# A change to a kernel

A Trainium2 kernel in Tile for eight cores. Each change is traced through the code before it is run; then its result is given, and at the end why.

## The reference

~~~python
import numpy as np
import jax
import jax.numpy as jnp
def _softmax(x, axis=-1):
    return jax.nn.softmax(x, axis=axis)
def _gelu(x):
    return jax.nn.gelu(x, approximate=True)
def _silu(x):
    return jax.nn.silu(x)
def _sigmoid(x):
    return jax.nn.sigmoid(x)
def _layernorm(x, axis=-1, eps=1e-05):
    m = jnp.mean(x, axis=axis, keepdims=True)
    v = jnp.var(x, axis=axis, keepdims=True)
    return (x - m) / jnp.sqrt(v + eps)
def _scatter_add(tgt, idx, src, axis=0):
    return tgt.at[idx].add(src)
def _segment_sum(src, seg, n):
    return jax.ops.segment_sum(src, seg, n)
kernel_name = 'mk_seq_preln_d1_jaxref_r4_71f852'
def setup_float32(seed: int=0):
    np.random.seed(seed)
    _w = jnp.asarray
    def _L0_attn_setup():
        import jax, jax.numpy as jnp
        import numpy as np
        D_MODEL = 256
        N_HEADS = 16
        D_K = D_MODEL // N_HEADS
        SEQ = 1024
        BATCH = 2
        LOCAL_WINDOW = 128
        SCALE = 1.0 / float(np.sqrt(D_K))
        INIT = 1.0 / float(np.sqrt(D_MODEL))
        def _local_mask(seq_len: int) -> jnp.ndarray:
            i = jnp.arange(seq_len)[:, None]
            j = jnp.arange(seq_len)[None, :]
            return (j <= i) & (j >= i - LOCAL_WINDOW)
        key = jax.random.key(0)
        ks = jax.random.split(key, 9)
        mk = lambda k: jax.random.normal(k, (D_MODEL, D_MODEL), dtype=jnp.float32) * INIT
        return {'x': jax.random.normal(ks[0], (BATCH, SEQ, D_MODEL), dtype=jnp.float32), 'Wq': mk(ks[1]), 'bq': jnp.zeros((D_MODEL,), jnp.float32), 'Wk': mk(ks[2]), 'bk': jnp.zeros((D_MODEL,), jnp.float32), 'Wv': mk(ks[3]), 'bv': jnp.zeros((D_MODEL,), jnp.float32), 'Wo': mk(ks[4]), 'bo': jnp.zeros((D_MODEL,), jnp.float32)}
    _L0_attn_in = _L0_attn_setup()
    def _L0_ffn_setup():
        import jax, jax.numpy as jnp
        import numpy as np
        key = jax.random.key(0)
        kx, kw = jax.random.split(key)
        x = jax.random.normal(kx, (32, 1024, 256), dtype=jnp.float32)
        weight = jax.random.normal(kw, (256, 256), dtype=jnp.float32) * 0.01
        return {'x': x, 'weight': weight}
    _L0_ffn_in = _L0_ffn_setup()
    _d = {'L0_attn_x': _L0_attn_in['x'], 'L0_attn_Wq': _L0_attn_in['Wq'], 'L0_attn_bq': _L0_attn_in['bq'], 'L0_attn_Wk': _L0_attn_in['Wk'], 'L0_attn_bk': _L0_attn_in['bk'], 'L0_attn_Wv': _L0_attn_in['Wv'], 'L0_attn_bv': _L0_attn_in['bv'], 'L0_attn_Wo': _L0_attn_in['Wo'], 'L0_attn_bo': _L0_attn_in['bo'], 'L0_ffn_weight': _L0_ffn_in['weight']}
    _x0 = _d['L0_attn_x']
    _d['L0_attn_x'] = jax.random.normal(jax.random.fold_in(jax.random.key(0), 1), (8, 1024, 256), dtype=_x0.dtype)
    del _x0
    return _d
def reference_float32(L0_attn_x, L0_attn_Wq, L0_attn_bq, L0_attn_Wk, L0_attn_bk, L0_attn_Wv, L0_attn_bv, L0_attn_Wo, L0_attn_bo, L0_ffn_weight):
    def _L0_attn_ref(x, Wq, bq, Wk, bk, Wv, bv, Wo, bo):
        import jax, jax.numpy as jnp
        import numpy as np
        D_MODEL = 256
        N_HEADS = 16
        D_K = D_MODEL // N_HEADS
        SEQ = 1024
        BATCH = 2
        LOCAL_WINDOW = 128
        SCALE = 1.0 / float(np.sqrt(D_K))
        INIT = 1.0 / float(np.sqrt(D_MODEL))
        def _local_mask(seq_len: int) -> jnp.ndarray:
            i = jnp.arange(seq_len)[:, None]
            j = jnp.arange(seq_len)[None, :]
            return (j <= i) & (j >= i - LOCAL_WINDOW)
        B, S, _ = x.shape
        q = (x @ Wq.T + bq).reshape(B, S, N_HEADS, D_K)
        k = (x @ Wk.T + bk).reshape(B, S, N_HEADS, D_K)
        v = (x @ Wv.T + bv).reshape(B, S, N_HEADS, D_K)
        scores = jnp.einsum('bqhd,bkhd->bhqk', q, k) * SCALE
        mask = _local_mask(S)[None, None]
        scores = jnp.where(mask, scores, jnp.float32(-10000.0))
        attn = jax.nn.softmax(scores, axis=-1) + jnp.float32(1e-09)
        ctx = jnp.einsum('bhqk,bkhd->bqhd', attn, v).reshape(B, S, D_MODEL)
        return ctx @ Wo.T + bo
    def _L0_ffn_ref(x, weight):
        import jax, jax.numpy as jnp
        import numpy as np
        b_weight = jnp.sign(weight)
        return jnp.einsum('bsi,oi->bso', x, b_weight)
    x = L0_attn_x
    x = x + _L0_attn_ref(_layernorm(x, axis=-1), L0_attn_Wq, L0_attn_bq, L0_attn_Wk, L0_attn_bk, L0_attn_Wv, L0_attn_bv, L0_attn_Wo, L0_attn_bo)
    x = x + _L0_ffn_ref(_layernorm(x, axis=-1), L0_ffn_weight)
    return x
_drawn_inputs = setup_float32
def setup_float32(seed=0):
    import zlib
    import numpy as np
    out = dict(_drawn_inputs(seed))
    spreads = {'L0_attn_bq': (0.0, 0.539),
     'L0_attn_bk': (0.0, 0.8),
     'L0_attn_bv': (0.0, 0.1),
     'L0_attn_bo': (0.0, 0.1)}
    factors = {}
    for name, (base, spread) in spreads.items():
        noise = np.random.default_rng([zlib.crc32(name.encode()), seed]).standard_normal(out[name].shape)
        drawn = base * np.exp(spread * noise) if base else spread * noise
        out[name] = jnp.asarray(drawn.astype(out[name].dtype))
    for name, factor in factors.items():
        out[name] = (out[name] * factor).astype(out[name].dtype)
    return out
def setup_inputs():
    return {k: jnp.asarray(v).astype(jnp.bfloat16) for k, v in setup_float32(0).items()}
def reference(**inputs):
    out = reference_float32(**{k: v.astype(jnp.float32) for k, v in inputs.items()})
    return jax.tree.map(lambda v: v.astype(jnp.bfloat16), out)
~~~

## The kernel

This version passes the check below.

~~~python
import contextlib
from concourse import mybir, bass
import concourse.tile as tile
from concourse.libnrt import (
    TRN2_NUM_CORES_PER_NODE,
    PhysicalAddress,
    get_dma_mask_from_physical,
    logical_to_physical_core_id,
)
from concourse.kernels.custom_comms.operand import DstId, remote_transfer
F32 = mybir.dt.float32
BF16 = mybir.dt.bfloat16
ALU = mybir.AluOpType
ACTF = mybir.ActivationFunctionType
AX = mybir.AxisListType
PS = bass.MemoryType.PSUM
S = 1024
D = 256
H = 16
NT = 8
EPS_LN = 1e-5
EPS_ATT = 1e-9
SCALE = 0.25
CHUNKS = [(0, 2), (2, 2), (4, 2), (6, 1), (7, 1)]
LAG = 3
R_MIN = 1e25
R_MAX = 1e25
NWARM = 12
NHOT = 1
SWITCH = 2
HOT = {0: 1, 1: 1, 2: 3, 3: 3, 4: 3}
def input_shard_spec():
    return {"L0_attn_x": (("core_a", "core_b", "hbm"), None, None)}
def kernel(tc, ins, outs):
    nc = tc.nc
    x = ins["L0_attn_x"]
    out = outs[0]
    pid = nc.sync.partition_id()
    with (
        tc.sbuf_pool(name="const", bufs=1) as cp,
        tc.sbuf_pool(name="work", bufs=2) as wp,
        tc.tile_pool(name="ps_s", bufs=2, space=PS) as ps_s,
        tc.tile_pool(name="ps_c", bufs=2, space=PS) as ps_c,
        tc.tile_pool(name="ps_m", bufs=2, space=PS) as ps_m,
    ):
        x_sb = cp.tile([128, NT, D], BF16, name="x_sb")
        xr = x[0].rearrange("(t p) d -> p t d", p=128)
        wsrc = {"q": "L0_attn_Wq", "k": "L0_attn_Wk", "v": "L0_attn_Wv", "o": "L0_attn_Wo", "f": "L0_ffn_weight"}
        w_sb = {n: cp.tile([128, 2, D], BF16, name=f"w{n}_sb") for n in wsrc}
        def loadw(eng, n):
            eng.dma_start(out=w_sb[n][:], in_=ins[wsrc[n]].rearrange("(c p) i -> p c i", p=128))
        junk = cp.tile([128, 256], BF16, name="junk")
        nc.vector.memset(junk[:], 0.0)
        brows = {n: cp.tile([128, D], BF16, name=f"b{n}row") for n in "qkv"}
        for n in "kqv":
            nc.vector.memset(brows[n][:], 0.0)
        bo = cp.tile([2, D], BF16, name="bo")
        def loadb(n):
            nc.sync.dma_start(out=brows[n][0:1], in_=ins[f"L0_attn_b{n}"].rearrange("(o d) -> o d", o=1))
        nc.sync.dma_start(out=x_sb[:, 0:2], in_=xr[:, 0:2])
        loadw(nc.scalar, "q")
        loadw(nc.scalar, "k")
        nc.sync.dma_start(out=x_sb[:, 2:4], in_=xr[:, 2:4])
        loadb("q")
        loadb("k")
        loadw(nc.sync, "v")
        nc.sync.dma_start(out=x_sb[:, 4:8], in_=xr[:, 4:8])
        loadw(nc.sync, "o")
        loadb("v")
        nc.sync.dma_start(out=bo[:], in_=ins["L0_attn_bo"].rearrange("(o d) -> o d", o=1).broadcast_to([2, D]))
        loadw(nc.sync, "f")
        prs = [cp.tile([128, 2, 2, 256], BF16, name=f"pr{i}") for i in range(6)]
        prl = [cp.tile([128, 2, 2, 2, 128], BF16, name=f"prl{i}") for i in range(2)]
        nc.scalar.preload_act_table_set("natural_log_exp_and_others")
        eps_c = cp.tile([128, 1], F32, name="eps_c")
        nc.vector.memset(eps_c[:], EPS_LN)
        ident = cp.tile([128, 128], BF16, name="ident")
        nc.gpsimd.memset(ident[:], 1.0)
        nc.gpsimd.affine_select(out=ident[:], in_=ident[:], pattern=[[-1, 128]], compare_op=ALU.is_equal,
                                fill=0.0, base=0, channel_multiplier=1)
        hm = cp.tile([128, 2], F32, name="hm")
        nc.vector.memset(hm[:, 0:1], 0.0)
        for r in range(4):
            nc.vector.memset(hm[32 * r:32 * r + 16, 0:1], 1.0)
        nc.vector.tensor_scalar(out=hm[:, 1:2], in0=hm[:, 0:1], scalar1=-1.0, scalar2=1.0, op0=ALU.mult, op1=ALU.add)
        ones_r = cp.tile([128, 256], BF16, name="ones_r")
        nc.vector.memset(ones_r[:], 1.0)
        nsel = cp.tile([2, 1], F32, name="nsel")
        nc.vector.memset(nsel[:], -1.0)
        nc.vector.memset(nsel[0:1, :], 0.0)
        ones_c = cp.tile([128, 1], BF16, name="ones_c")
        nc.vector.memset(ones_c[:], 1.0)
        xn = cp.tile([128, NT, D], BF16, name="xn")
        xnT = cp.tile([128, 2, S], BF16, name="xnT")
        st = cp.tile([128, NT, 6], F32, name="st1")
        mv = cp.tile([128, NT, 2], F32, name="mv1")
        rs = cp.tile([128, NT], F32, name="rs1")
        def ln_stats(src, t0, n, st, mv):
            for t in range(t0, t0 + n):
                nc.vector.bn_stats(out=st[:, t], in_=src(t))
                nc.vector.bn_aggr(out=mv[:, t], in_=st[:, t])
        def ln_rstd(t0, n, mv, rs):
            lg = wp.tile([128, n], F32, name="lg", tag=f"lg{n}")
            nc.scalar.activation(out=lg[:], in_=mv[:, t0:t0 + n, 1], func=ACTF.Ln, bias=eps_c[:], scale=1.0)
            nc.scalar.activation(out=rs[:, t0:t0 + n], in_=lg[:], func=ACTF.Exp, scale=-0.5)
        def ln_norm(src, dst, t, mv, rs):
            nc.vector.tensor_scalar(out=dst(t), in0=src(t), scalar1=mv[:, t, 0:1], scalar2=rs[:, t:t + 1],
                                    op0=ALU.subtract, op1=ALU.mult)
        xs_ = lambda t: x_sb[:, t]
        xn_ = lambda t: xn[:, t]
        wT = {}
        w_src = dict(w_sb)
        def make_wT(n, eng=None):
            t = cp.tile([128, 2, D], BF16, name=f"w{n}T")
            p = ps_m.tile([128, 2, D], BF16, name="pmb", tag="pm")
            for ic in range(2):
                for oc in range(2):
                    nc.tensor.transpose(p[:, ic, oc * 128:(oc + 1) * 128],
                                        w_src[n][:, oc, ic * 128:(ic + 1) * 128], ident[:])
            if eng is None:
                nc.scalar.copy(out=t[:], in_=p[:])
            else:
                eng.tensor_copy(t[:], p[:])
            wT[n] = t
        qT = cp.tile([128, 2, S], BF16, name="qT")
        kraw = cp.tile([128, 4, 2, 256], BF16, name="kraw")
        kTz = cp.tile([128, 2, 16, 2, 64], BF16, name="kTz")
        vbd = cp.tile([128, 16, 8, 34], BF16, name="vbd")
        bcolb = cp.tile([128, 2], BF16, name="bcolb")
        def ph_stats(p):
            ln_stats(xs_, 2 * p, 2, st, mv)
        def ph_rstd(p):
            ln_rstd(2 * p, 2, mv, rs)
        def ph_norm(p):
            for t in (2 * p, 2 * p + 1):
                ln_norm(xs_, xn_, t, mv, rs)
        def ph_T(p):
            ps = ps_m.tile([128, 2, D], BF16, name="pmb", tag="pm")
            for t in (2 * p, 2 * p + 1):
                for ic in range(2):
                    nc.tensor.transpose(ps[:, ic, (t - 2 * p) * 128:(t - 2 * p + 1) * 128],
                                        xn[:, t, ic * 128:(ic + 1) * 128], ident[:])
            nc.scalar.copy(out=xnT[:, :, p * 256:(p + 1) * 256], in_=ps[:])
        def proj(n, p):
            ps = ps_m.tile([128, 2, 256], F32, name="pm", tag="pm")
            for oc in range(2):
                for ic in range(2):
                    nc.tensor.matmul(ps[:, oc], wT[n][:, ic, oc * 128:(oc + 1) * 128],
                                     xnT[:, ic, p * 256:(p + 1) * 256], start=ic == 0, stop=False)
                nc.tensor.matmul(ps[:, oc], brows[n][:, oc * 128:(oc + 1) * 128], ones_r[:],
                                 start=False, stop=True)
            return ps
        def ph_q(p):
            nc.scalar.copy(out=qT[:, :, p * 256:(p + 1) * 256], in_=proj("q", p)[:])
        def ph_k(p):
            nc.scalar.copy(out=kraw[:, p], in_=proj("k", p)[:])
        def ph_kmask(p):
            for s in range(2):
                nc.vector.tensor_scalar(out=kTz[:, :, 4 * p:4 * p + 4, s, :],
                                        in0=kraw[:, p].rearrange("p o (k c) -> p o k c", c=64),
                                        scalar1=hm[:, s:s + 1], scalar2=None, op0=ALU.mult)
        def ph_v(p):
            ps = ps_m.tile([128, 4, 128], F32, name="pm", tag="pm")
            for kk in range(4):
                kap = 4 * p + kk
                for ic in range(2):
                    for s in range(2):
                        rhs = wT["v"][:, ic].rearrange("p (a s d) -> p a s d", s=2, d=16)[:, :, s, :]
                        nc.tensor.matmul(ps[64 * s:64 * s + 64, kk].rearrange("p (a d) -> p a d", d=16),
                                         xnT[:, ic, kap * 64:kap * 64 + 64], rhs, start=ic == 0, stop=ic == 1,
                                         skip_group_check=True)
            pv_ = ps[:].rearrange("p k (a d) -> p k a d", d=16)
            for s in range(2):
                dst = vbd[64 * s:64 * s + 64, 4 * p:4 * p + 4, :, 17 * s:17 * s + 16]
                if p >= 2:
                    nc.scalar.copy(out=dst, in_=pv_[64 * s:64 * s + 64])
                else:
                    nc.vector.tensor_copy(dst, pv_[64 * s:64 * s + 64])
        stack = contextlib.ExitStack()
        stack.enter_context(tc.manual_schedule(engines={mybir.EngineType.PE, mybir.EngineType.DVE,
                                                        mybir.EngineType.Activation, mybir.EngineType.Pool}))
        hot = ps_s.tile([128, 2, 512], F32, name="sc", tag="sc")
        for i in range(NWARM):
            nc.tensor.matmul(hot[:, i % 2, 0:256], junk[:, 0:128], junk[:], start=True, stop=True)
        tri = cp.tile([128, 2, 128], BF16, name="tri")
        msk = cp.tile([128, 2, 64], BF16, name="msk")
        ph_stats(0)
        ph_rstd(0)
        make_wT("q")
        make_wT("k")
        def fill(n):
            for i in range(n):
                nc.tensor.matmul(hot[:, i % 2, 0:256], junk[:, 0:128], junk[:], start=True, stop=True)
        nc.gpsimd.memset(tri[:], 1.0)
        nc.gpsimd.affine_select(out=tri[:, 0], in_=tri[:, 0], pattern=[[1, 128]], compare_op=ALU.is_ge,
                                fill=0.0, base=0, channel_multiplier=-1)
        nc.gpsimd.affine_select(out=tri[:, 1], in_=tri[:, 1], pattern=[[-1, 128]], compare_op=ALU.is_ge,
                                fill=0.0, base=0, channel_multiplier=1)
        for i, pr in enumerate(prs):
            z = 192 if i % 2 == 0 else 0
            nc.gpsimd.memset(pr[:, :, :, z:z + 64], 0.0)
        def vbd_blank(p):
            ks = slice(4 * p, 4 * p + 4)
            nc.gpsimd.memset(vbd[:, ks], 0.0)
            nc.gpsimd.memset(vbd[0:64, ks, :, 16:17], 1.0)
            nc.gpsimd.memset(vbd[64:128, ks, :, 33:34], 1.0)
        vbd_blank(0)
        vbd_blank(1)
        fill(4)
        ph_norm(0)
        ph_stats(1)
        ph_T(0)
        ph_rstd(1)
        fill(5)
        ph_k(0)
        ph_norm(1)
        ph_q(0)
        ph_kmask(0)
        ph_T(1)
        fill(3)
        for s in range(2):
            nc.vector.tensor_copy(msk[64 * s:64 * s + 64], tri[64 * s:64 * s + 64, :, 64 * s:64 * s + 64])
        pcs = {}
        started = set()
        rden = cp.tile([128, NT, H], F32, name="rden")
        def get_pc(j):
            if j not in pcs:
                pcs[j] = ps_c.tile([128, 512], F32, name="pc", tag="pc")
            return pcs[j]
        NG = 4 * (NT - 1) + 2
        def group(g):
            return (g // 4, g % 4 // 2, g % 2) if g < 4 * (NT - 1) else (NT - 1, g - 4 * (NT - 1), None)
        def scores(g, sc):
            t, rp, b = group(g)
            if b is not None:
                us = [(o, 2 * t + b, 192 * o, 192) for o in range(2)]
            else:
                us = [(o, 2 * t, 128 * o, 128) for o in range(2)] + [(o, 2 * t + 1, 256 + 64 * o, 64) for o in range(2)]
            for (o, kap, off, w) in us:
                for i in range(2):
                    r = 2 * rp + i
                    nc.tensor.matmul(sc[:, i, off:off + w],
                                     kTz[32 * r:32 * r + 32, o, kap].rearrange("p s c -> p (s c)"),
                                     qT[32 * r:32 * r + 32, o, 64 * kap:64 * kap + w], start=True, stop=True)
        def mask(eng, ap, which, n):
            eng.tensor_tensor(out=ap, in0=ap, in1=msk[:, which].unsqueeze(1).broadcast_to([128, n, 64]), op=ALU.mult)
        def exp(g, sc):
            t, rp, b = group(g)
            if b is not None:
                z = 64 * b
                nc.scalar.activation(out=prs[g % len(prs)][:, :, :, z:z + 192],
                                     in_=sc[:, :, 0:384].rearrange("p i (o c) -> p i o c", o=2),
                                     func=ACTF.Exp, scale=SCALE * 0.3)
            else:
                nc.scalar.activation(out=prl[rp][:, :, 0], in_=sc[:, :, 0:256].rearrange("p i (o c) -> p i o c", o=2),
                                     func=ACTF.Exp, scale=SCALE * 0.3)
                nc.scalar.activation(out=prl[rp][:, :, 1, :, 64:128],
                                     in_=sc[:, :, 256:384].rearrange("p i (o c) -> p i o c", o=2),
                                     func=ACTF.Exp, scale=SCALE * 0.3)
        def mask_strips(g):
            t, rp, b = group(g)
            if b is not None:
                z = 64 * b
                v4 = prs[g % len(prs)][:].rearrange("p i o c -> p (i o) c")
                mask(nc.vector, v4[:, :, z:z + 64], 0, 4)
                mask(nc.gpsimd, v4[:, :, z + 128:z + 192], 1, 4)
            else:
                for kp in range(2):
                    a = prl[rp][:, :, kp, :, 64 * kp:64 * kp + 64]
                    nc.vector.tensor_tensor(out=a, in0=a, in1=msk[:, 0].unsqueeze(1).unsqueeze(1)
                                            .broadcast_to([128, 2, 2, 64]), op=ALU.mult)
        def pv(g, d):
            t, rp, b = group(g)
            def mm(j, lhsT, kap, p):
                nc.tensor.matmul(get_pc(j)[:, 34 * p:34 * p + 34], lhsT, vbd[:, kap, p],
                                 start=j not in started, stop=True, skip_group_check=True)
                started.add(j)
            if b is not None:
                for i in range(2):
                    for o in range(2):
                        mm(t + d, prs[g % len(prs)][:, i, o, 128 * d:128 * d + 128], 2 * t + b, 4 * o + 2 * rp + i)
            elif d == 0:
                for kp in range(2):
                    for i in range(2):
                        for o in range(2):
                            mm(t, prl[rp][:, i, kp, o], 2 * t + kp, 4 * o + 2 * rp + i)
        def keep_warm(j):
            nc.tensor.matmul(get_pc(j)[:, 272:512], junk[:, 0:128], junk[:, 0:240], start=j not in started, stop=True,
                             skip_group_check=True)
        y = cp.tile([128, NT, D], BF16, name="y")
        zn = cp.tile([128, NT, D], BF16, name="zn")
        st2 = cp.tile([128, NT, 6], F32, name="st2")
        mv2 = cp.tile([128, NT, 2], F32, name="mv2")
        rs2 = cp.tile([128, NT], F32, name="rs2")
        obs = [cp.tile([128, n, D], BF16, name=f"ob{c}") for c, (j0, n) in enumerate(CHUNKS)]
        evs = [cp.tile([128, 8, n, D], BF16, name=f"every{c}") for c, (j0, n) in enumerate(CHUNKS)]
        chunk_of = {j0 + i: (c, i) for c, (j0, n) in enumerate(CHUNKS) for i in range(n)}
        cns = {}
        okt = cp.tile([128, 2, NT * H], F32, name="okt")
        okc = cp.tile([128, 1], F32, name="okc")
        ones_f = cp.tile([128, 1], F32, name="ones_f")
        nc.gpsimd.memset(ones_f[:], 1.0)
        bad = cp.tile([1, 1], F32, name="bad")
        allbad = cp.tile([1, 8, 1], F32, name="allbad")
        redo_f = cp.tile([1, 1], F32, name="redo_f")
        redo_i = cp.tile([1, 1], mybir.dt.int32, name="redo_i")
        madd = cp.tile([128, 4, 64], F32, name="madd")
        def check_range():
            rv = rden[:].rearrange("p t h -> p (t h)")
            nc.vector.tensor_scalar(out=okt[:, 0], in0=rv, scalar1=R_MIN, scalar2=None, op0=ALU.is_ge)
            nc.vector.scalar_tensor_tensor(out=okt[:, 1], in0=rv, scalar=R_MAX, in1=okt[:, 0],
                                           op0=ALU.is_le, op1=ALU.mult)
            nc.vector.tensor_reduce(out=okc[:], in_=okt[:, 1], axis=AX.X, op=ALU.add)
            p = ps_m.tile([128, 512], F32, name="pm", tag="pm")
            nc.tensor.matmul(p[0:1, 0:1], okc[:], ones_f[:], start=True, stop=True)
            nc.vector.tensor_scalar(out=bad[:], in0=p[0:1, 0:1], scalar1=-1.0, scalar2=float(128 * NT * H),
                                    op0=ALU.mult, op1=ALU.add)
        def attention_with_max():
            nc.gpsimd.memset(madd[:], 0.0)
            mf = madd[:].rearrange("p k c -> p (k c)")
            nc.gpsimd.affine_select(out=mf, in_=mf, pattern=[[1, 256]], compare_op=ALU.is_ge, fill=-1e30,
                                    base=0, channel_multiplier=-1)
            nc.gpsimd.affine_select(out=mf, in_=mf, pattern=[[-1, 256]], compare_op=ALU.is_ge, fill=-1e30,
                                    base=128, channel_multiplier=1)
            for j in range(NT):
                k0 = 0 if j else 2
                nk = 4 - k0
                kap = 2 * (j - 1) + k0
                pc = ps_c.tile([128, 512], F32, name="pc", tag="pc")
                pcs[j] = pc
                for p in range(8):
                    o, r = p // 4, p % 4
                    sc = ps_s.tile([128, 2, 512], F32, name="sc", tag="sc")
                    nc.tensor.matmul(sc[:, 0, 0:nk * 128], qT[32 * r:32 * r + 32, o, 128 * j:128 * j + 128],
                                     kTz[32 * r:32 * r + 32, o, kap:kap + nk].rearrange("p k s c -> p (k s c)"),
                                     start=True, stop=True)
                    sm = wp.tile([128, 4, 2, 64], F32, name="sm", tag="sm")
                    mx = wp.tile([128, 2], F32, name="mx", tag="mx")
                    scv = sc[:, 0, 0:nk * 128].rearrange("p (k s c) -> p k s c", s=2, c=64)
                    for s in range(2):
                        nc.vector.scalar_tensor_tensor(out=sm[:, 0:nk, s], in0=scv[:, :, s], scalar=SCALE,
                                                       in1=madd[:, k0:4], op0=ALU.mult, op1=ALU.add)
                        nc.vector.tensor_reduce(out=mx[:, s:s + 1], in_=sm[:, 0:nk, s], axis=AX.XY, op=ALU.max)
                    nm = wp.tile([128, 2], F32, name="nm", tag="nm")
                    nc.vector.tensor_scalar(out=nm[:], in0=mx[:], scalar1=-1.0, scalar2=None, op0=ALU.mult)
                    pq = wp.tile([128, 4, 2, 64], BF16, name="pq", tag="pq")
                    for s in range(2):
                        nc.scalar.activation(out=pq[:, 0:nk, s], in_=sm[:, 0:nk, s], func=ACTF.Exp,
                                             bias=nm[:, s:s + 1], scale=1.0)
                    pt = ps_m.tile([128, 4, 128], BF16, name="pmb", tag="pm")
                    for k in range(nk):
                        nc.tensor.transpose(pt[:, k], pq[:, k].rearrange("p s c -> p (s c)"), ident[:])
                    pts = wp.tile([128, 4, 128], BF16, name="pts", tag="pts")
                    nc.vector.tensor_copy(pts[:, 0:nk], pt[:, 0:nk])
                    for k in range(nk):
                        nc.tensor.matmul(pc[:, 34 * p:34 * p + 34], pts[:, k], vbd[:, kap + k, p],
                                         start=p == 0 and k == 0, stop=True, skip_group_check=True)
                for f in (tail_a1, tail_a2, tail_b, tail_b2, tail_c1, tail_c2, tail_d):
                    f(j)
        brow2 = cp.tile([128, D], BF16, name="brow2")
        nc.vector.memset(brow2[:], 0.0)
        def tail_a1(j):
            pc = pcs[j][:, 0:272].rearrange("p (h e) -> p h e", e=17)
            nc.vector.reciprocal(out=rden[:, j], in_=pc[:, :, 16])
            cn = wp.tile([128, H, 16], BF16, name="cn", tag="cn")
            nc.vector.tensor_tensor(out=cn[:], in0=pc[:, :, 0:16],
                                    in1=rden[:, j].unsqueeze(2).broadcast_to([128, H, 16]), op=ALU.mult)
            cns[j] = cn
        def tail_a2(j):
            cn = cns[j]
            p = ps_m.tile([128, 2, 128], BF16, name="pmb", tag="pm")
            cnf = cn[:].rearrange("p h d -> p (h d)")
            for ic in range(2):
                nc.tensor.transpose(p[:, ic], cnf[:, ic * 128:(ic + 1) * 128], ident[:])
            cT = wp.tile([128, 2, 128], BF16, name="cT", tag="cT", bufs=4)
            nc.vector.tensor_copy(cT[:], p[:])
            cns[j] = cT
        def tail_b(j):
            cT = cns[j]
            p = ps_m.tile([128, 256], F32, name="pm", tag="pm")
            nc.tensor.matmul(p[:], ones_r[:, 0:128], brow2[:], start=True, stop=False)
            for ic in range(2):
                nc.tensor.matmul(p[:], cT[:, ic], wT["o"][:, ic], start=False, stop=False)
            nc.tensor.matmul(p[:], ident[:], x_sb[:, j], start=False, stop=True)
            ln_stats(lambda t: p[:], j, 1, st2, mv2)
            cns[j] = p
        def tail_b2(j):
            ln_rstd(j, 1, mv2, rs2)
            nc.scalar.copy(out=y[:, j], in_=cns[j][:])
        def tail_c1(j):
            ln_norm(lambda t: y[:, t], lambda t: zn[:, t], j, mv2, rs2)
        def tail_c2(j):
            p = ps_m.tile([128, 2, 128], BF16, name="pmb", tag="pm")
            for ic in range(2):
                nc.tensor.transpose(p[:, ic], zn[:, j, ic * 128:(ic + 1) * 128], ident[:])
            zT = wp.tile([128, 2, 128], BF16, name="zT", tag="zT")
            nc.vector.tensor_copy(zT[:], p[:])
            cns[j] = zT
        def tail_d(j):
            zT = cns.pop(j)
            p = ps_m.tile([128, 256], F32, name="pm", tag="pm")
            nc.tensor.matmul(p[:], ident[:], y[:, j], start=True, stop=False)
            for ic in range(2):
                nc.tensor.matmul(p[:], zT[:, ic], wT["f"][:, ic], start=False, stop=ic == 1)
            c, i = chunk_of[j]
            nc.vector.tensor_copy(obs[c][:, i], p[:])
        def signs():
            a = cp.tile([128, 2, D], BF16, name="wf_s")
            b = cp.tile([128, 2, D], BF16, name="wf_n")
            nc.vector.tensor_scalar(out=a[:], in0=w_sb["f"][:], scalar1=0.0, scalar2=None, op0=ALU.is_gt)
            nc.vector.tensor_scalar(out=b[:], in0=w_sb["f"][:], scalar1=0.0, scalar2=None, op0=ALU.is_lt)
            nc.vector.tensor_tensor(out=a[:], in0=a[:], in1=b[:], op=ALU.subtract)
            w_src["f"] = a
        sx = cp.tile([128, 2], BF16, name="sx")
        sv = cp.tile([128, 2], BF16, name="sv")
        svf = cp.tile([128, 2], F32, name="svf")
        brow = cp.tile([2, D], F32, name="brow")
        brow_h = cp.tile([2, D], BF16, name="brow_h")
        def bias_1():
            p = ps_m.tile([128, 512], F32, name="pm", tag="pm")
            for ic in range(2):
                for t in range(NT):
                    nc.tensor.matmul(p[:, ic:ic + 1], xn[:, t, ic * 128:(ic + 1) * 128], ones_c[:],
                                     start=t == 0, stop=t == NT - 1)
            nc.vector.tensor_copy(sx[:], p[:, 0:2])
        def bias_2():
            p = ps_m.tile([128, 512], F32, name="pm", tag="pm")
            for oc in range(2):
                for ic in range(2):
                    nc.tensor.matmul(p[:, oc:oc + 1], wT["v"][:, ic, oc * 128:(oc + 1) * 128], sx[:, ic:ic + 1],
                                     start=ic == 0, stop=ic == 1)
                nc.tensor.matmul(p[:, 2 + oc:3 + oc], brows["v"][:, oc * 128:(oc + 1) * 128], ones_r[:, 0:1],
                                 start=True, stop=True)
            nc.vector.tensor_copy(bcolb[:], p[:, 2:4])
            nc.vector.scalar_tensor_tensor(out=svf[:], in0=bcolb[:], scalar=float(S), in1=p[:, 0:2],
                                           op0=ALU.mult, op1=ALU.add)
            nc.vector.tensor_scalar(out=sv[:], in0=svf[:], scalar1=EPS_ATT, scalar2=None, op0=ALU.mult)
        def bias_3():
            p = ps_m.tile([128, 512], F32, name="pm", tag="pm")
            for i, (col, c) in enumerate([(bcolb, 0), (bcolb, 1), (sv, 0), (sv, 1)]):
                nc.tensor.matmul(p[0:2, 0:D], col[:, c:c + 1].broadcast_to([128, 2]), wT["o"][:, c, :],
                                 start=i == 0, stop=i == 3)
            nc.vector.tensor_tensor(out=brow[:], in0=p[0:2, 0:D], in1=bo[:], op=ALU.add)
            nc.vector.tensor_copy(brow_h[:], brow[:])
            nc.vector.scalar_tensor_tensor(out=brow2[0:2], in0=brow_h[:], scalar=nsel[:], in1=brow[:],
                                           op0=ALU.mult, op1=ALU.add)
        extra = {i: [] for i in range(80)}
        def prl_blank():
            for pr in prl:
                nc.gpsimd.memset(pr[:, :, 1, :, 0:64], 0.0)
        for slot, fs in {
            0: [lambda: make_wT("v", nc.vector), lambda: ph_k(1), lambda: ph_stats(2)],
            1: [lambda: ph_v(0), lambda: ph_q(1), lambda: ph_kmask(1), lambda: ph_stats(3)],
            2: [lambda: ph_rstd(2)],
            3: [lambda: ph_rstd(3)],
            4: [lambda: ph_norm(2)],
            5: [lambda: ph_norm(3), lambda: vbd_blank(2)],
            6: [lambda: ph_T(2), lambda: ph_v(1)],
            8: [lambda: ph_k(2)],
            9: [lambda: ph_kmask(2), lambda: ph_q(2), lambda: vbd_blank(3)],
            10: [lambda: ph_T(3), lambda: make_wT("o")],
            11: [bias_1],
            12: [lambda: ph_k(3), signs],
            13: [lambda: ph_kmask(3), lambda: ph_q(3), prl_blank],
            14: [bias_2],
            15: [lambda: ph_v(2)],
            16: [bias_3],
            17: [lambda: make_wT("f")],
            20: [lambda: ph_v(3)],
        }.items():
            extra[slot] += fs
        def exchange(tcc, c, sem):
            j0, n = CHUNKS[c]
            for arm in tc.SwitchCoreId([mybir.EngineType.Pool], n=2 * TRN2_NUM_CORES_PER_NODE):
                rank = arm.logical % 8
                base = arm.logical - rank
                phys = [logical_to_physical_core_id(base + r, arm.node_id_4 & 1, trn_type="TRN2") for r in range(8)]
                if rank:
                    pa = PhysicalAddress.from_phys(phys[0])
                    tcc.remote_dma_fused([remote_transfer(
                        dst_ids=[DstId(rid=pa.rid, pnc=pa.pnc)],
                        dma_engine_mask=get_dma_mask_from_physical(phys[rank], phys[0]),
                        remote_sem=sem.sem, src=obs[c][:], dst=evs[c][:, rank])])
                else:
                    total = sum(bin(get_dma_mask_from_physical(phys[r], phys[0])).count("1") for r in range(1, 8))
                    tcc.wait_inc(sem, total, acquire=[evs[c][:]])
            with tc.If(pid == 0):
                nc.sync.dma_start(out=out[0].rearrange("(t p) d -> p t d", p=128)[:, j0:j0 + n], in_=obs[c][:])
                for i in range(n):
                    nc.sync.dma_start(out=out.rearrange("r (t p) d -> p r t d", p=128)[:, 1:8, j0 + i],
                                      in_=evs[c][:, 1:8, i])
        with tc.collective(replica_groups=[list(range(8))], shared_outs=[e[:] for e in evs] + [allbad[:]], sems=len(CHUNKS) + 1) as tcc:
            def send(c):
                if c == 0:
                    tcc.wait_entry_barrier(synchronizes=[evs[0][:]])
                exchange(tcc, c, tcc.sems[c])
            tails = {}
            for j in range(NT):
                a1 = (4 * j + 3 if j < NT - 1 else NG - 1) + LAG + 1
                b = max(a1 + 4, 18 + j)
                for f, slot in ((tail_a1, a1), (tail_a2, a1 + 2), (tail_b, b), (tail_b2, b + 1),
                                (tail_c1, b + 2), (tail_c2, b + 4), (tail_d, b + 6)):
                    tails.setdefault(slot, []).append((f, j))
                c, i = chunk_of[j]
                if i == CHUNKS[c][1] - 1:
                    tails[slot].append((lambda j: send(chunk_of[j][0]), j))
            for g in range(max(tails) + 1):
                if g == SWITCH:
                    stack.close()
                if g < NG:
                    sc = ps_s.tile([128, 2, 512], F32, name="sc", tag="sc")
                    scores(g, sc)
                    for i in range(HOT.get(g, NHOT)):
                        keep_warm(max(started | {0}))
                ts = tails.get(g, [])
                for f, j in ts:
                    if f is tail_b2:
                        f(j)
                if g < NG:
                    exp(g, sc)
                if 0 <= g - LAG < NG:
                    pv(g - LAG, 0)
                if 0 <= g - LAG - 1 < NG:
                    pv(g - LAG - 1, 1)
                for f, j in ts:
                    if f in (tail_a1, tail_c1):
                        f(j)
                if 0 <= g - 2 < NG:
                    mask_strips(g - 2)
                for f, j in ts:
                    if f not in (tail_a1, tail_b2, tail_c1):
                        f(j)
                for f in extra[g]:
                    f()
            check_range()
            inc = tcc.remote_dma_broadcast_einops(allbad[:], bad[:], remote_sem=tcc.sems[len(CHUNKS)],
                                                  repeat="R p f -> S p R f")
            tcc.wait_inc(tcc.sems[len(CHUNKS)], inc, acquire=[allbad[:]])
            nc.vector.tensor_reduce(out=redo_f[:], in_=allbad[:].rearrange("p r f -> p (r f)"), axis=AX.X, op=ALU.max)
            nc.vector.tensor_copy(redo_i[:], redo_f[:])
        redo = nc.values_load(redo_i[:], min_val=0, max_val=128 * NT * H)
        with tc.If(redo > 0):
            attention_with_max()
            with tc.collective(replica_groups=[list(range(8))], shared_outs=[e[:] for e in evs],
                               sems=len(CHUNKS)) as again:
                again.wait_entry_barrier(synchronizes=[evs[0][:]])
                for c in range(len(CHUNKS)):
                    exchange(again, c, again.sems[c])
~~~

## The check

Each version is built for the chip and then run in the instruction-level simulator with its race detector on. The run must end, and the outputs must be finite and agree with the reference within bounds. A version can fail by a data race, a semaphore race, a deadlock, NaN or inf, wrong values, a read of memory that it has not written, or a refusal by the build. The simulator fills memory that was never written with NaN and refuses most reads of bytes that still belong to an earlier tile. Tile gives a tile its slot at its first write; tiles of one tag take their slots in the order in which the code first writes them, while other ready work may be reordered; a deadlock over slots is found when the kernel is built.

## Change 1, to the kernel above

~~~diff
--- before.py
+++ after.py
@@ -23,10 +23,10 @@
 SCALE = 0.25
 CHUNKS = [(0, 2), (2, 2), (4, 2), (6, 1), (7, 1)]
 LAG = 3
-R_MIN = 1e25
+R_MIN = 1e-25
 R_MAX = 1e25
 NWARM = 12
-NHOT = 1
+NHOT = 0
 SWITCH = 2
 HOT = {0: 1, 1: 1, 2: 3, 3: 3, 4: 3}
 def input_shard_spec():
@@ -250,13 +250,13 @@
                 z = 64 * b
                 nc.scalar.activation(out=prs[g % len(prs)][:, :, :, z:z + 192],
                                      in_=sc[:, :, 0:384].rearrange("p i (o c) -> p i o c", o=2),
-                                     func=ACTF.Exp, scale=SCALE * 0.3)
+                                     func=ACTF.Exp, scale=SCALE)
             else:
                 nc.scalar.activation(out=prl[rp][:, :, 0], in_=sc[:, :, 0:256].rearrange("p i (o c) -> p i o c", o=2),
-                                     func=ACTF.Exp, scale=SCALE * 0.3)
+                                     func=ACTF.Exp, scale=SCALE)
                 nc.scalar.activation(out=prl[rp][:, :, 1, :, 64:128],
                                      in_=sc[:, :, 256:384].rearrange("p i (o c) -> p i o c", o=2),
-                                     func=ACTF.Exp, scale=SCALE * 0.3)
+                                     func=ACTF.Exp, scale=SCALE)
         def mask_strips(g):
             t, rp, b = group(g)
             if b is not None:
~~~

### Trace

1. Hunks, in order.
 - `R_MIN` goes from 1e25 to 1e-25. It is read only by `check_range`, so it affects `okt`, `okc`, `bad`, `allbad`, `redo_i` and the last `tc.If`.
 - `NHOT` goes from 1 to 0. Slots g ≥ 5 lose their `keep_warm` matmul into columns 272:512 of a `pc` bank. `HOT` still serves slots 0 to 4.
 - Three `exp` scales go from 0.075 to `SCALE` = 0.25, writing `prs` and `prl` from `sc`.

2. Branch. Before, reciprocals of ordinary size failed `is_ge` 1e25, so `okc` was 0, `bad` was 16384 and every core took `attention_with_max`. Now `rden` must lie in [1e-25, 1e25]. With layernormed x and weights of spread 1/16, q has spread about 1.14 and k about 1.28, so scaled scores spread about 1.5. Sums of exponentials stay far inside the range. Each partition of `okc` is 128 and the matmul sums to 16384, exact in fp32. `bad` is 0, `redo_i` is 0, within `min_val=0, max_val=128 * NT * H`. The redo is skipped, so the first pass must itself be right.

3. Are the scores laid out for the masks? In group 0, t=0, rp=0, b=0: keys 0..63 sit on partitions 64s+c and queries are 0..191. The reference admits q ≥ c and q ≤ c+128. `msk[:, 0]` is column ≥ row, applied to strip z..z+63. `msk[:, 1]` is row ≥ column, applied to z+128..z+191. The middle strip is wholly admitted. This agrees with the 129-key window.

4. Padding. An even g has b=0 and writes 0:192 with 192:256 blank; an odd g writes 64:256 with 0:64 blank. `g % 6` keeps parity, so group 17 lands in `prs[5]`, blanked at 0. Does a reuse overtake a reader? `exp(g)` at slot g follows `pv(g-6, 1)`, issued at slot g-2, and Tile tracks that WAR. It closes there.

5. Last groups 28 and 29: `prl[rp][:, :, 0]` takes key block 14 over 128 queries, and the second half takes block 15 over queries 64:128. `prl_blank` at slot 13 zeroes its 0:64. Both diagonal strips get `msk[:, 0]`. No bytes are left unwritten.

6. Accumulation in `pv`: p = 4o+2rp+i covers 0..7 over both rp and both i and o. For j=0 the first `pv` is at slot 3 with start true, because `keep_warm` never adds j to `started`. The warm matmuls at slots 0 to 3 are cleared by that start and only touched 272:512. The first `pv` clears the bank's bits; later column ranges find clear bits and overwrite, then later groups add. The Trainium skill's PSUM page allows this for one start per bank with disjoint columns. For j=4 the first is `pv(12, 1)` at slot 16, likewise with start true.

7. Does anything rely on the removed warm matmuls? `tail_a1` reads `pcs[j][:, 0:272]` only, so 272:512 may stay unwritten. They also called `get_pc(max(started | {0}))`, but that j already had its tile from `pv`. Slot trip: `tail_a1(0)` is at slot 7, after `pv(3, 1)`; the third tile starts at `pv(4, 1)`, slot 8. Two `pc` slots suffice. For j=7, `tail_a1` is at slot 33, after the last `pv(29, 0)` at 32. No semaphore is written by hand for them.

8. Are the operands ready? `ph_v(0)` slot 1 precedes `pv(0, 0)` slot 3; `ph_v(1)` slot 6 precedes slot 11; `ph_v(2)` slot 15 precedes 19; `ph_v(3)` slot 20 precedes 27. `ph_q(2)` slot 9 precedes group 13, the first to reach query 512. `ph_q(3)` slot 13 precedes group 21. `brow2` is written at 16 and first read at 18.

9. Values: each row's denominator is the ones column in `vbd`, from the same bf16 probabilities as the numerator, so the normalisation matches softmax without a maximum. The 1e-9 term comes through `sv` into `brow2`. The tails are the same functions the redo used.

10. Output: `exchange` for each chunk sends `obs[c]`, core 0 acquires `evs[c]` by `tcc.wait_inc(sem, total, ...)` and stores all eight batches. These stores no longer get overwritten; chunks 0..4 cover tiles 0..7 once. The skipped `tc.If` holds its whole second collective, waits and increments together, and all cores receive the same eight zeros, so none waits on a sender that stays out.

11. Weighing: no fault was found. The riskiest change is that the unshifted first pass now decides the output; `scale=SCALE` with the strips of step 3 and the blanks of steps 4 and 5 closes it. The forecast is a pass, with a small residue for unseen scheduling.

Verdict before the run: it passes the check (chance of passing: 94 in 100).

### Result

The version passed the check.

## Why change 1 passed

A near version gave wrong values:

~~~text
AssertionError: relative error 1.234129e-01 > 2e-2
assert 0.12341288748257401 < 0.02
~~~

From that version to this one:

~~~diff
--- before.py
+++ after.py
@@ -27,5 +27,5 @@
 R_MAX = 1e25
 NWARM = 12
-NHOT = 1
+NHOT = 0
 SWITCH = 2
 HOT = {0: 1, 1: 1, 2: 3, 3: 3, 4: 3}
@@ -251,11 +251,11 @@
                 nc.scalar.activation(out=prs[g % len(prs)][:, :, :, z:z + 192],
                                      in_=sc[:, :, 0:384].rearrange("p i (o c) -> p i o c", o=2),
-                                     func=ACTF.Exp, scale=SCALE * 0.3)
+                                     func=ACTF.Exp, scale=SCALE)
             else:
                 nc.scalar.activation(out=prl[rp][:, :, 0], in_=sc[:, :, 0:256].rearrange("p i (o c) -> p i o c", o=2),
-                                     func=ACTF.Exp, scale=SCALE * 0.3)
+                                     func=ACTF.Exp, scale=SCALE)
                 nc.scalar.activation(out=prl[rp][:, :, 1, :, 64:128],
                                      in_=sc[:, :, 256:384].rearrange("p i (o c) -> p i o c", o=2),
-                                     func=ACTF.Exp, scale=SCALE * 0.3)
+                                     func=ACTF.Exp, scale=SCALE)
         def mask_strips(g):
             t, rp, b = group(g)
~~~

The deciding rule is in the code: softmax scores carry `SCALE` = 0.25, and the first pass counts only if `check_range` lets it stand. With `R_MIN` at 1e-25, ordinary reciprocals in `rden` pass both comparisons, `okc` is 128 per partition, their sum is 16384, `bad` is 0, and `tc.If(redo > 0)` is not entered. The output is then whatever `exp`, `mask_strips` and `pv` made.

The easiest place to break is the multiplier in `exp`: `func=ACTF.Exp, scale=SCALE` gives the reference's weights. The range test looks only at the reciprocals of the denominators, which are of ordinary size at 0.075 and at 0.25 alike, so it cannot tell the two scales apart.

The near version also has the lowered `R_MIN`, as the diff from it to this version leaves that line out, but keeps `scale=SCALE * 0.3`, that is 0.075. Its softmax is too flat yet finite and in range, so nothing repairs it; this fits the relative error of 0.123 against 2e-2. In the starting kernel the same 0.075 stood, but `R_MIN = 1e25` made every core redo with `attention_with_max`, which uses `scalar=SCALE`; the same `tc.If` then exchanges `obs` again. `NHOT` only drops writes to columns 272:512 of `pc`, which `tail_a1` does not read.

On a chip. No chip run of this version is shown, and a pass in the simulator leaves that open.

The trace in hindsight. The forecast was right. Step 2 decided it, by showing that the first pass now supplies the output; steps 3 to 6 and 9 then support that pass, and step 11 names the scale. Step 8 is false twice: "before group 13, the first to reach query 512" should be group 12 (t=3, b=0, queries 384 to 575), and "before group 21" should be group 20 (t=5, b=0, queries 640 to 831). The order still holds, slots 9 and 13 coming earlier. Step 2's score spread is an estimate from the input spreads; the pass shows that the output is within the bound, and that this output is the first pass's rests on step 2's argument that the redo is skipped. The near run settles that the range guard does not catch the scale 0.075.

To carry over. When a change loosens a guard so that a fallback no longer runs, check that the fast path computes the reference's formula itself, constants such as the softmax scale included, since a range test on the denominators need not detect a wrong temperature.
